# A change to a kernel

A Trainium2 kernel in raw Bass. Each change is traced through the code before it is run; then its result is given, and at the end why.

## The inputs

From the reference program:

~~~python
kernel_name = 'mk_xattn_ffn_d4_seqx_r8_7ae67a'
~~~

The reference program's inputs, by name, type and shape:

~~~text
x: float32 [8, 256, 128]
ctx_1024: float32 [8, 256, 128]
fside_BxSxS2_0: float32 [8, 256, 256]
mask_BxSxS2_bk0: bool [8, 256, 256]
mask_Bx1xSxS2_ik1: int32 [8, 1, 256, 256]
mask_Bx1xSxS2_if1: int32 [8, 1, 256, 256]
L0_xattn_position_bias: float32 [16, 256, 256]
L0_xattn_Wq: float32 [1024, 128]
L0_xattn_Wk: float32 [1024, 128]
L0_xattn_Wv: float32 [1024, 128]
L0_xattn_Wo: float32 [128, 1024]
L0_ffn_keys: float32 [16, 128]
L0_ffn_w1: float32 [16, 512, 128]
L0_ffn_b1: float32 [16, 512]
L0_ffn_w2: float32 [16, 128, 512]
L0_ffn_b2: float32 [16, 128]
L0_ffn_rw: float32 [16, 128]
L0_ffn_rb: float32 [16]
L1_xattn_Wq: float32 [128, 128]
L1_xattn_bq: float32 [128]
L1_xattn_Wk: float32 [128, 128]
L1_xattn_bk: float32 [128]
L1_xattn_Wv: float32 [128, 128]
L1_xattn_bv: float32 [128]
L1_xattn_Wo: float32 [128, 128]
L1_xattn_bo: float32 [128]
L1_ffn_gate_w: float32 [8, 128]
L1_ffn_lb_bias: float32 [8]
L1_ffn_expert_gate_w: float32 [8, 64, 128]
L1_ffn_expert_up_w: float32 [8, 64, 128]
L1_ffn_expert_down_w: float32 [8, 128, 64]
L1_ffn_shared_gate_w: float32 [128, 128]
L1_ffn_shared_up_w: float32 [128, 128]
L1_ffn_shared_down_w: float32 [128, 128]
L2_ffn_gate_w: float32 [16, 128]
L2_ffn_w1: float32 [16, 64, 128]
L2_ffn_w2: float32 [16, 128, 64]
L2_ffn_sfc1: float32 [256, 128]
L2_ffn_sfc2: float32 [256, 128]
L2_ffn_sfc3: float32 [128, 256]
L3_xattn_Wq: float32 [128, 128]
L3_xattn_bq: float32 [128]
L3_xattn_Wk: float32 [128, 128]
L3_xattn_bk: float32 [128]
L3_xattn_Wv: float32 [128, 128]
L3_xattn_bv: float32 [128]
L3_xattn_Wo: float32 [128, 128]
L3_xattn_bo: float32 [128]
L3_ffn_fast_b: float32 [16, 16]
L3_ffn_w_fc: float32 [512, 128]
L3_ffn_w_proj: float32 [128, 512]
L3_ffn_u: float32 [512, 16]
L3_ffn_v: float32 [16, 128]
L3_ffn_gate: float32 []
~~~

## The kernel

This version passes the check below. Parts that the changes do not touch are left out, as marked.

~~~python
from contextlib import ExitStack
import numpy as np
import concourse.bass as bass
from concourse import mybir
F32 = mybir.dt.float32
F16 = mybir.dt.float16
BF16 = mybir.dt.bfloat16
I32 = mybir.dt.int32
U32 = mybir.dt.uint32
U8 = mybir.dt.uint8
ALU = mybir.AluOpType
ACT = mybir.ActivationFunctionType
AX = mybir.AxisListType
P = 128
B = 8
S = 256
SB = S // P
D = 128
TILES = B * SB
CHUNK = 512
CT = CHUNK // P
CHUNKS = B * S // CHUNK
H = 16
HG = 4
GROUPS = H // HG
DH0 = 64
DH = D // H
PAIRS = H // 2
# ... lines 29 to 31 left out
EMAX = 16
FT0 = F0 // P
BIG = 1e30
FLOOR = -5e29
LIFT = 7.0
# ... lines 37 to 41 left out
    scale = base[None, :] ** (pos / 512.0)[:, None]
# ... lines 43 to 56 left out
    split = np.stack([-(row // 8 >= 2).astype(float), -(row // 8 % 2 == 1).astype(float)], 1)
# ... lines 58 to 61 left out
    rows_of = np.stack([64 * (np.arange(HG) % 2) + 32 * (np.arange(HG) // 2), 32 * np.arange(HG)])
    drop = -((p[None, :, None] >= rows_of[:, None, :]) & (p[None, :, None] < rows_of[:, None, :] + 3)).astype(float)
    drop = np.broadcast_to(drop.transpose(1, 0, 2)[:, :, :, None], (P, 2, HG, P)).reshape(P, 2 * HG, P)
    at = np.broadcast_to(np.arange(EMAX, dtype=float), (P, EMAX))
# ... lines 66 to 72 left out
        self.eng, self.sem, self.base, self.n = eng, sem, 0, 0
    def step(self, ins):
        ins.then_inc(self.sem, 1)
        self.n += 1
        return self
    def settle(self):
        self.eng.wait_ge(self.sem, self.base + self.n)
# ... lines 80 to 85 left out
def wait(eng, sem, value):
    if isinstance(value, int) and value <= 0:
        return
    eng.wait_ge(sem, value)
# ... lines 90 to 97 left out
def build(nc, io, out, upto=99):
    ctx = ExitStack()
    with ctx:
        def sem(name):
            return ctx.enter_context(nc.semaphore(name))
        psum = ctx.enter_context(nc.psum_tensor("bank", [P, 8 * 512], F32))
        bank = [psum[:, k * 512:(k + 1) * 512] for k in range(8)]
        width = 53100
        sbuf = ctx.enter_context(nc.sbuf_tensor("sbuf", [P, width], F32))
        top = [0]
        def take(shape, dt=F32):
# ... lines 109 to 120 left out
        xn_t = take([B * S])
        eye = take([P])
        eye16 = take([P], BF16)
        ones = take([P])
        drop = take([2 * HG, P], BF16)
        split = take([2])
# ... lines 127 to 129 left out
        top[0] = 36800
        far = {}
# ... lines 132 to 145 left out
        far_in = sem("far_in")
# ... lines 147 to 152 left out
        FAR_LOADS = len(far)
        x_done = sem("x_done")
        x_steps = [0]
        nonlocal_x = [0]
        programs = {"sync": [], "gpsimd": [], "scalar": [], "vector": [], "tensor": []}
        dve_chain = sem("dve_chain")
        chains = {}
        def dve(eng):
            if "v" not in chains:
                chains["v"] = Chain(eng, dve_chain)
            return chains["v"]
# ... lines 164 to 189 left out
        nrm_xt = sem("nrm_xt")
# ... lines 191 to 199 left out
        top[0] = phases
# ... lines 201 to 223 left out
        body = top[0]
        def norm(kind, need_t=True):
# ... lines 226 to 247 left out
            def pool(g):
                g.wait_ge(nrm_dve, n + 2)
                g.tensor_tensor(rstd, var, half, ALU.pow).then_inc(nrm_rstd, 1)
            def tensor(pe):
                if n == 0:
                    pe.wait_ge(const_in, 48)
                for k in range(CHUNKS):
                    pe.wait_ge(nrm_xn, CHUNKS * n + k + 1)
                    if k >= 2:
                        pe.wait_ge(nrm_xt, CHUNKS * nt + k - 1)
                    for j in range(CT):
                        last = pe.transpose(bank[k % 2][:, j * P:(j + 1) * P], xn[:, CT * k + j, :], eye)
                    last.then_inc(nrm_turned, 1)
            def scalar(act):
                for k in range(CHUNKS):
                    act.wait_ge(nrm_turned, CHUNKS * nt + k + 1)
                    act.activation(xn_t[:, k * CHUNK:(k + 1) * CHUNK], bank[k % 2][:, :], ACT.Copy).then_inc(nrm_xt, 1)
# ... lines 265 to 271 left out
        turns = [0]
        def gate(layer):
            E = (E0, E1, E2)[layer]
# ... lines 275 to 366 left out
            def scalar(act):
                act.wait_ge(g_val, base["val"] + 1)
                if layer == 1:
                    act.activation(hitw[:, :, 0:E], hit[:, :, 0:E], ACT.Exp).then_inc(g_exp, 1)
                else:
                    act.activation(wk[:, :, 0:K], wk[:, :, 0:K], ACT.Exp).then_inc(g_exp, 1)
                for k in range(CHUNKS):
                    act.wait_ge(g_turned, base["turned"] + k + 1)
                    act.activation(gates_t[0:E, k * CHUNK:(k + 1) * CHUNK], bank[4 + k][0:E, :], ACT.Copy)\
                       .then_inc(g_t, 1)
# ... lines 377 to 482 left out
        def attention(layer, need_t):
# ... lines 484 to 518 left out
            EXPS, PROBS = 2 if masked else 4, 4
# ... lines 520 to 556 left out
            VS = hd + 2
# ... lines 558 to 563 left out
            QK_JOBS = 8 if wide else 4
# ... lines 565 to 629 left out
                            for tile, kind in ((raw_m, "mask1_"), (raw_b, "bias1_")):
                                sp.dma_start(tile[:, k, :], io[kind + name][bass.ds(i * 2 + p, 1)].rearrange("b p c -> p (b c)"))\
                                  .then_inc(mask_in[p], 16)
                def contexts(i, p):
                    sp.dma_start(ctx_t[p], io["ctx_t"][:, bass.ds((i * 2 + p) * S, S)]).then_inc(ctx_in[p], 16)
# ... lines 635 to 663 left out
                def split_(g_, q, k):
                    g_.wait_ge(s["evacuated"], q.b * JOBS + k + 1)
                    to, _ = part_tiles(q, k)
                    g_.tensor_tensor(to[1], like(x32[:, k % 2, :], to[1]), to[0], ALU.subtract).then_inc(s["halved"], 1)
# ... lines 668 to 677 left out
            def tensor(pe):
# ... lines 679 to 734 left out
                def maxima(pe, q, g):
                    pe.wait_ge(s["cut"], group(q, g) * 2 + 2)
                    job = tr_job("maxima", q, g)
                    wait(pe, s["freed"], job)
                    to = bank[TR][:, 0:S // 2].bitcast(BF16)
                    for m in range(SB):
                        last = pe.transpose(to[:, m * P:(m + 1) * P], parts[:, m, :], eye16)
                    last.then_inc(s["turned"], 1)
                def weigh(pe, q, n):
# ... lines 744 to 751 left out
                    for c, (_, rows, at) in enumerate(heads_of(n)):
                        sh = shift[rows, (n // 2) % 2, :].unsqueeze(1).to_broadcast([rows.stop - rows.start, SB, S])
# ... lines 754 to 756 left out
                    for m in range(SB):
                        for k, (a, b_) in enumerate(((kh, qh), (kl, qh), (kh, ql)) if wide else ((ks, qs),)):
                            for c, (_, rows, _) in enumerate(heads_of(n)):
                                t = n if wide else n // 2
                                last = pe.matmul(bank[W_BANK[c]][:, m * S:(m + 1) * S], a[q.p][rows, t, m * P:(m + 1) * P],
                                                 b_[q.p][rows, t, :], start=False, stop=m == 1 and k == (2 if wide else 0),
                                                 skip_group_check=True)
                    last.then_inc(s["weighed"], 1)
                def mix(pe, q, n):
# ... lines 766 to 772 left out
                    for c, (h, _, _) in enumerate(heads_of(n)):
# ... lines 774 to 776 left out
                        for m in range(SB):
                            at = (c * SB + m) * VS if wide else (m * H + h) * VS
                            for t in range(SB):
                                keys = slice(c * HW + t * S + m * P, c * HW + t * S + (m + 1) * P)
                                for k, (a, b_) in enumerate(((p_high, vh), (p_high, vl), (p_low, vh))):
                                    last = pe.matmul(o[:, at:at + VS], a[:, n % PROBS, keys], b_[:, t, :],
                                                     start=first and m == 0 and t == 0 and k == 0, stop=t == 1 and k == 2,
                                                     skip_group_check=True)
# ... lines 785 to 810 left out
            def scalar(act):
# ... lines 812 to 814 left out
                def project(act, q, k):
# ... lines 816 to 819 left out
                    if wide or k >= QK_JOBS:
# ... lines 821 to 825 left out
                        scale = DH0 ** -0.5 if k < QK_JOBS and k % 2 == 0 else 1.0
                        to, src = part_tiles(q, k)
                        act.activation(like(copy, to[0]), src, ACT.Copy, scale=scale)
                        last = act.activation(to[0], src, ACT.Copy, scale=scale)
                    else:
                        pair, kind = divmod(k, 2)
                        for c in range(2):
                            m = 2 * pair + c
                            bias = (bqs if kind == 0 else bk)[:, m:m + 1]
                            last = act.activation(copy[:, c * S:(c + 1) * S], b_[:, c * S:(c + 1) * S], ACT.Identity,
                                                  bias=bias, scale=DH ** -0.5 if kind == 0 else 1.0)
                    last.then_inc(s["evacuated"], 1)
                def maxima(act, q, g):
                    act.wait_ge(s["turned"], tr_job("maxima", q, g) + 1)
                    wait(act, s["weighed"], group(q, g) * 2 - 2)
                    act.activation(shift[:, g % 2, :], bank[TR][:, 0:S // 2].bitcast(BF16), ACT.Copy)\
                       .then_inc(s["shifts"], 1)
                    act.wait_ge(s["shifts"], group(q, g) + 1)
                    act.sem_inc(s["freed"], 1)
                def expo(act, q, n):
                    at = pair_no(q, n)
                    wait(act, s["probs"], (at - EXPS + 1) * 2)
                    if masked:
                        act.wait_ge(s["biased"], at + 1)
                        act.activation(exps[:, n % EXPS, :], biased[:, n % 2, :], ACT.Exp)
                        wait(act, s["mixed"], at - PROBS + 1)
                        act.activation(p_high[:, n % PROBS, :], biased[:, n % 2, :], ACT.Exp).then_inc(s["highs"], 1)
                    else:
                        act.wait_ge(s["weighed"], at + 1)
                        act.activation(exps[:, n % EXPS, :], w_pair, ACT.Exp).then_inc(s["exps"], 1)
                def high(act, q, n):
                    at = pair_no(q, n)
# ... lines 858 to 871 left out
            def vector(v):
# ... lines 873 to 881 left out
                    v.tensor_scalar(bqs, bq, DH ** -0.5, None, ALU.mult).then_inc(s["halved"], 1)
                    v.sem_inc(s["gathered"], 1)
                def masks(v, q, k):
                    if not masked:
                        return
                    to = (add_q, add_t)[k][q.p]
# ... lines 888 to 892 left out
                    else:
                        v.wait_ge(mask_in[q.p], q.i * 64 + 64)
                        wait(v, s["masks"], q.b * 2 + k)
                        if k == 0:
                            wait(v, s["scored"], q.b * NP - NP)
                        c.step(v.tensor_scalar(low, raw_m[:, 1 - k, :], 0.0, -BIG, ALU.is_equal, ALU.mult)).settle()
                        last = v.tensor_tensor(to, low, raw_b[:, 1 - k, :], ALU.add)
                    last.then_inc(s["masks"], 1)
                def split_(v, q, k):
                    v.wait_ge(s["evacuated"], q.b * JOBS + k + 1)
                    n = (q.p * JOBS + k) % 2
                    if k == QK_JOBS:
                        to, _ = part_tiles(q, k)
                        v.tensor_tensor(to[1], like(x32[:, n, :], to[1]), to[0], ALU.subtract).then_inc(s["halved"], 1)
                        return
                    pair, kind = divmod(k, 2)
                    c.step(v.tensor_copy(high[:, n, :], x32[:, n, :])).settle()
                    if k == 0:
                        wait(v, s["weighed"], q.b * NP - NP)
                    v.scalar_tensor_tensor((qs, ks)[kind][q.p][:, 2 * pair:2 * pair + 2, :],
                                           high[:, n, :].rearrange("p (a b) -> p a b", b=S), split[:, kind:kind + 1],
                                           x32[:, n, :].rearrange("p (a b) -> p a b", b=S), ALU.mult, ALU.add)\
                     .then_inc(s["halved"], 1)
                def scores(v, q, n):
                    v.wait_ge(s["scored"], pair_no(q, n) + 1)
                    at = slice(n % 2, HG, 2) if wide else slice(2 * (n % 2), 2 * (n % 2) + 2)
                    v.tensor_reduce(row_max[:, (n // 2) % 2, :, at].rearrange("p m j -> p j m"),
                                    s_pair.rearrange("p (j m c) -> p j m c", j=2, c=S), AX.X, ALU.max).then_inc(s["maxed"], 1)
                def cut(v, q, g):
                    v.wait_ge(s["maxed"], group(q, g) * 2 + 2)
                    if not (isinstance(q.b, int) and q.b == g == 0):
                        v.wait_ge(s["turned"], 1 + (tr_job("maxima", q, g - 1) if g else tr_job("maxima", q.move(-1), GROUPS - 1)))
                    rm = row_max[:, g % 2, :, :]
                    v.tensor_scalar(part_of[:, :, :, 0], rm, FLOOR, None, ALU.max).then_inc(s["cut"], 1)
                    v.wait_ge(s["cut"], group(q, g) * 2 + 1)
                    v.scalar_tensor_tensor(part_of[:, :, :, 1], rm, FLOOR, part_of[:, :, :, 0], ALU.max, ALU.subtract)\
                     .then_inc(s["cut"], 1)
                def weigh(v, q, n):
                    if not masked:
                        return
                    at = pair_no(q, n)
                    v.wait_ge(s["weighed"], at + 1)
                    wait(v, s["highs"], at - 1)
                    if not wide and n == 0:
                        v.wait_ge(s["masks"], q.b * 2 + 2)
                    if wide:
                        if isinstance(q.b, int) and q.b == 0 and n % 2 == 0:
                            v.wait_ge(biast_in[n // 2], 16)
                        add = bias_t[:, 2 * n:2 * n + 2, :]
                    else:
                        add = add_t[q.p].unsqueeze(1).to_broadcast([P, 2, HW])
                    v.tensor_tensor(biased[:, n % 2, :].rearrange("p (j c) -> p j c", c=HW),
                                    w_pair.rearrange("p (j c) -> p j c", c=HW), add, ALU.add).then_inc(s["biased"], 1)
                def mix(v, q, n):
                    if not wide:
                        return
                    v.wait_ge(s["mixed"], pair_no(q, n) + 1)
# ... lines 950 to 952 left out
                    wait(v, s["gathered"], q.b * PAIRS + n - 1)
                    c.step(v.tensor_scalar(rd, o[:, :, :, hd], 1 / BIG, None, ALU.max)).settle()
                    c.step(v.reciprocal(rd, rd)).settle()
                    to = att[q.p].rearrange("p m (h d) -> p h m d", d=hd)[:, 2 * n:2 * n + 2]
                    v.tensor_tensor(to, o[:, :, :, 0:hd], rd.unsqueeze(3).to_broadcast([P, 2, SB, hd]), ALU.mult)\
                     .then_inc(s["gathered"], 1)
                def gather(v, q, _):
                    if wide:
                        return
                    v.wait_ge(s["mixed"], q.b * NP + NP)
                    o = bank[O_BANK[q.p]][:, 0:SB * H * VS].rearrange("p (m h c) -> p m h c", h=H, c=VS)
                    c.step(v.reciprocal(rden, o[:, :, :, hd])).settle()
                    v.tensor_tensor(att[q.p].rearrange("p m (h d) -> p m h d", d=hd), o[:, :, :, 0:hd],
                                    rden.unsqueeze(3).to_broadcast([P, SB, H, hd]), ALU.mult).then_inc(s["gathered"], 1)
                def out(v, q, _):
                    v.wait_ge(s["turned"], tr_job("out", q) + 1)
                    xs = x[:, bass.ds(q.b * SB, SB), :]
                    v.tensor_tensor(xs, bank[TR][:, 0:S].rearrange("p (t d) -> p t d", d=D), xs, ALU.add)\
                     .then_inc(x_done, 1)
                    v.wait_ge(x_done, q.b + 1 + x0)
                    v.sem_inc(s["freed"], 1)
                steps = {"masks": masks, "scores": scores, "cut": cut, "weigh": weigh,
                         "mix": mix, "gather": gather, "out": out,
                         "chained": 2 * (2 * PAIRS if wide else QK_JOBS + 1 + (2 if layer == 1 else 0))}
                if not wide:
                    steps["split"] = split_
                walk(v, steps, JOBS, c)
            programs["sync"].append(sync)
            programs["gpsimd"].append(pool)
# ... lines 982 to 987 stand in the diff
                "w16",
                "up",
                "hidden",
                "low",
                "down",
                "added",
            )}
            w_in = [sem(f"e0_w_in{p}") for p in range(2)]
            x0 = x_steps[0]
            normed = CHUNKS * turns[0]
            U = CHUNKS * FT0
            TU = 2 * U
            LAG = 4
            BUFS = 8
            LOW_AHEAD, ADDED_AHEAD = 4, 2
            SCALE = 2.0 ** 8
            x_steps[0] += E0 * CHUNKS
            top[0] = body
            w1 = [take([F0]) for _ in range(2)]
            w2 = [take([FT0 * D]) for _ in range(2)]
            b1 = [take([FT0]) for _ in range(2)]
            w1_16 = [take([2, F0], F16) for _ in range(2)]
# ... lines 1010 to 1016 left out
            def sync(sp):
                def load(i, p):
                    e = i * 2 + p
                    sp.dma_start(w1[p], io["w1"][bass.ds(e, 1)].rearrange("e p f -> p (e f)")).then_inc(w_in[p], 16)
                    sp.dma_start(w2[p], io["w2"][bass.ds(e, 1)].rearrange("e p t d -> p (e t d)")).then_inc(w_in[p], 16)
                    sp.dma_start(b1[p], io["b1"][bass.ds(e, 1)].rearrange("e p f -> p (e f)")).then_inc(w_in[p], 16)
                wait(sp, x_done, nonlocal_x[0])
# ... lines 1024 to 1029 left out
            def pool(g):
                g.sem_inc(s["low"], LOW_AHEAD)
                g.wait_ge(nrm_xt, normed)
                for k in range(CHUNKS):
                    c = slice(k * CHUNK, (k + 1) * CHUNK)
                    g.tensor_copy(x16[:, 0, c], xn_t[:, c]).then_inc(s["x16"], 1)
                    g.wait_ge(s["x16"], 2 * k + 1)
                    g.tensor_tensor(x16[:, 1, c], xn_t[:, c], x16[:, 0, c], ALU.subtract).then_inc(s["x16"], 1)
                with g.Fori(0, E0 // 2) as i:
                    for u in range(TU):
                        g.wait_ge(s["hidden"], i * TU + u + 1)
                        g.tensor_tensor(hid16[1][:, u % BUFS, :], hid[:, u % 4, :], hid16[0][:, u % BUFS, :], ALU.subtract)\
                         .then_inc(s["low"], 1)
            def tensor(pe):
                pe.wait_ge(x_done, x0)
# ... lines 1045 to 1058 left out
                def down(i, u):
                    p, f = u // U, u % FT0
                    out_no = u // FT0
                    pe.wait_ge(s["low"], i * TU + u + 1 + LOW_AHEAD)
                    if f == 0:
                        pe.wait_ge(s["added"], i * 2 * CHUNKS + out_no - 1 + ADDED_AHEAD)
                    for j in range(CT):
                        for k, (h, w) in enumerate(PASSES):
                            last = pe.matmul(bank[4 + out_no % 2][:, j * P:(j + 1) * P],
# ... lines 1068 to 1070 left out
                                             skip_group_check=True)
# ... lines 1072 to 1082 left out
            def scalar(act):
                with act.Fori(0, E0 // 2) as i:
                    for u in range(TU):
                        if u % U == 0:
                            act.wait_ge(w_in[u // U], i * 48 + 48)
                        act.wait_ge(s["up"], i * TU + u + 1)
                        act.wait_ge(s["low"], i * TU + u - 3 + LOW_AHEAD)
                        for to in (hid[:, u % 4, :], hid16[0][:, u % BUFS, :]):
                            last = act.activation(to, bank[u % 4][:, :], ACT.Gelu, bias=b1[u // U][:, u % FT0:u % FT0 + 1],
                                                  scale=1 / SCALE)
                        last.then_inc(s["hidden"], 1)
# ... lines 1094 to 1131 left out
        def feed_forward(layer, waits):
# ... lines 1133 to 1140 left out
            x0 = x_steps[0]
            normed = CHUNKS * turns[0]
            x_steps[0] += CHUNKS
            top[0] = body
            E = (0, E1, E2, 0)[layer]
# ... lines 1146 to 1150 left out
            if layer == 3:
# ... lines 1152 to 1156 left out
                scale = take([8])
                low = take([F0])
# ... lines 1159 to 1162 left out
            else:
                wg, wu, wd = (far[f"w{c}{layer}"] for c in "gud")
                spread = expert1 if layer == 1 else far["expert"]
                SCALE = 2.0 ** 8
# ... lines 1167 to 1172 left out
            def pool(g):
                g.wait_ge(nrm_xt, normed)
                for k in range(CHUNKS):
                    c = slice(k * CHUNK, (k + 1) * CHUNK)
                    g.tensor_copy(x16[:, 0, c], xn_t[:, c]).then_inc(s["x16"], 1)
                    g.wait_ge(s["x16"], 2 * k + 1)
                    g.tensor_tensor(x16[:, 1, c], xn_t[:, c], x16[:, 0, c], ALU.subtract).then_inc(s["x16"], 1)
# ... lines 1180 to 1198 left out
            def tensor(pe):
# ... lines 1200 to 1217 left out
                with pe.Fori(0, CHUNKS // 2) as i:
# ... lines 1219 to 1238 left out
                    def down(u):
# ... lines 1240 to 1243 left out
                        for j in range(CT):
                            last = pe.matmul(bank[6 + p][:, j * P:(j + 1) * P], hid[:, u % K, j * P:(j + 1) * P],
                                             wd[:, t, :], start=t == 0 and j == 0, stop=t == NT - 1,
                                             skip_group_check=True)
# ... lines 1248 to 1253 left out
            def scalar(act):
                with act.Fori(0, CHUNKS // 2) as i:
                    for u in range(2 * NT):
                        act.wait_ge(s["inner"], i * 2 * NT + u + 1)
                        act.wait_ge(s["hidden"], i * 2 * NT + u + 1)
                        act.activation(acted[:, u % K, :], bank[u % 2][:, :], ACT.Relu if layer == 3 else ACT.Silu,
                                       scale=1.0 if layer == 3 else 1 / SCALE)\
                           .then_inc(s["acted"], 1)
# ... lines 1262 to 1314 left out
            def add(v, i, p):
                v.wait_ge(s["down"], i * 2 * NT + (p + 1) * NT + K)
                xs = x[:, bass.ds((i * 2 + p) * CT, CT), :]
                v.tensor_tensor(xs, bank[6 + p][:, :].rearrange("p (t d) -> p t d", d=D), xs, ALU.add).then_inc(x_done, 1)
            def sync(sp):
                with sp.Fori(0, CHUNKS) as i:
                    wait_alone(sp, x_done, i + 1 + x0, sp_step)
                    sp.dma_start(out[:, bass.ds(i * CT, CT), :], x[:, bass.ds(i * CT, CT), :]).then_inc(stored, 16)
                sp.wait_ge(stored, 16 * CHUNKS)
# ... lines 1324 to 1330 left out
        def retention():
# ... lines 1332 to 1344 left out
            x0 = x_steps[0]
            x_steps[0] += B
            normed = CHUNKS * norms[0]
# ... lines 1348 to 1392 left out
            def sync(sp):
                wait(sp, x_done, x0)
                def load(i, p):
                    sp.dma_start(tok[p], io["ctx"][:, bass.ds((i * 2 + p) * SB, SB), :]).then_inc(c_in[p], 16)
                load(0, 0)
                load(0, 1)
                with sp.Fori(1, B // 2) as i:
                    for p in range(2):
                        wait_alone(sp, s["state"], i * 2 + p - 1, sp_step)
                        wait_alone(sp, s["spread"], i * 2 + p - 1, sp_step)
                        load(i, p)
            def pool(g):
                g.wait_ge(x_done, x0)
                for p in range(2):
                    g.memset(v_own[p], 0.0).then_inc(s["ready"], 1)
            def tensor(pe):
# ... lines 1409 to 1415 left out
                def scores(pe, q, u):
                    t, g = divmod(u, GROUPS)
                    if u == 0:
                        pe.wait_ge(s["spread"], q.b + 1)
                    wait(pe, s["masked"], q.b * UNITS + u - 1)
                    pe.matmul(bank[u % 2][:, :], k_t[q.p][:, t * P:(t + 1) * P],
                              q_own[q.p][:, HG * g:HG * g + HG, t * P:(t + 1) * P], start=True, stop=True)\
                      .then_inc(s["scored"], 1)
                def mix(pe, q, u):
                    t, g = divmod(u, GROUPS)
                    pe.wait_ge(s["masked"], q.b * UNITS + u + 1)
                    if u == 0:
                        wait(pe, x_done, q.b - 1 + x0)
                    for j in range(HG):
                        h = HG * g + j
                        last = pe.matmul(bank[4 + q.p][:, t * P:(t + 1) * P], prob[:, u % 3, j, :],
                                         v_own[q.p][:, t, h * D:(h + 1) * D], start=u == 0 and j == 0,
                                         stop=g == GROUPS - 1 and j == HG - 1 and t == 0, skip_group_check=True)
                    last.then_inc(s["mixed"], 1)
                def state(pe, q, _):
                    pe.wait_ge(s["rotated"], q.b + 1)
                    wait(pe, s["kept"], q.b)
                    pe.matmul(bank[3][:, 0:P], qk[q.p][:, 1, 0, :], tok[q.p][:, 0, :], start=True, stop=True)\
                      .then_inc(s["state"], 1)
                def inter(pe, q, _):
                    pe.wait_ge(s["kept"], q.b + 1)
                    pe.matmul(bank[4 + q.p][:, P:2 * P], q_t[q.p][:, P:2 * P], kept, start=False, stop=True,
                              skip_group_check=True).then_inc(s["output"], 1)
                walk_r(pe, {"turn": turn_pe, "scores": scores, "mix": mix, "state": state, "inter": inter})
            def scalar(act):
                act.wait_ge(far_in, 16 * FAR_LOADS)
                act.wait_ge(s["ready"], 2)
                def turn_act(act, q, _):
                    act.wait_ge(s["turned"], q.b + 1)
                    wait(act, s["output"], q.b - 1)
# ... lines 1451 to 1459 left out
            def vector(v):
                c = dve(v)
                v.wait_ge(far_in, 16 * FAR_LOADS)
                v.wait_ge(nrm_xn, normed)
                def rotate(v, q, _):
                    v.wait_ge(c_in[q.p], q.i * 16 + 16)
                    wait(v, s["state"], q.b - 1)
                    for k in range(2):
                        src = tok[q.p] if k else xn[:, bass.ds(q.b * SB, SB), :]
                        pair = src.rearrange("p t (n two) -> p t n two", two=2)
# ... lines 1470 to 1476 left out
                def scores(v, q, u):
                    v.wait_ge(s["scored"], q.b * UNITS + u + 1)
                    wait(v, s["mixed"], q.b * UNITS + u - 2)
                    v.tensor_tensor(prob[:, u % 3], bank[u % 2][:, :].rearrange("p (h c) -> p h c", c=P),
                                    far["causal"].unsqueeze(1).to_broadcast([P, HG, P]), ALU.mult).then_inc(s["masked"], 1)
                def state(v, q, _):
                    v.wait_ge(s["state"], q.b + 1)
                    wait(v, s["output"], q.b)
                    v.tensor_tensor(kept, bank[3][:, 0:P], far["block"], ALU.mult).then_inc(s["kept"], 1)
                def add(v, q, _):
                    v.wait_ge(s["output"], q.b + 1)
                    xs = x[:, bass.ds(q.b * SB, SB), :]
                    v.tensor_tensor(xs, bank[4 + q.p][:, 0:S].rearrange("p (t d) -> p t d", d=D), xs, ALU.add)\
                     .then_inc(x_done, 1)
                walk_r(v, {"rotate": rotate, "scores": scores, "state": state, "add": add, "chained": 4}, c)
            programs["sync"].append(sync)
            programs["gpsimd"].append(pool)
            programs["tensor"].append(tensor)
            programs["scalar"].append(scalar)
            programs["vector"].append(vector)
        def sublayers():
            norm(0)
            attention(0, turns[0])
            yield
            nonlocal_x[0] = x_steps[0]
            programs["sync"].append(far_sync)
            norm(1)
# ... lines 1504 to 1510 stand in the diff
            yield
            norm(4, need_t=False)
            retention()
            yield
            norm(5)
# ... lines 1516 to 1522 stand in the diff
            yield
        for n, _ in enumerate(sublayers()):
            if n + 1 == upto:
                break
        block = ctx.enter_context(nc.Block())
        @block.sync
        def _(sp):
            for part in programs["sync"]:
                part(sp)
        @block.gpsimd
        def _(g):
            for part in programs["gpsimd"]:
                part(g)
        @block.scalar
        def _(act):
            for part in programs["scalar"]:
                part(act)
        @block.vector
        def _(v):
            for part in programs["vector"]:
                part(v)
# ... lines 1544 to 1547 left out
def laid_out(a):
# ... lines 1549 to 1554 left out
    r["mask0_t"] = f["mask_BxSxS2_bk0"].transpose(0, 2, 1)
    r["mask1_q"] = f["mask_Bx1xSxS2_ik1"][:, 0]
    r["mask1_t"] = r["mask1_q"].transpose(0, 2, 1)
    r["bias1_q"] = f["fside_BxSxS2_0"]
    r["bias1_t"] = r["bias1_q"].transpose(0, 2, 1)
    r["bias0_q"] = f["L0_xattn_position_bias"]
    r["bias0_t"] = r["bias0_q"].transpose(0, 2, 1)
    for n in ("mask0_q", "mask0_t", "mask1_q", "mask1_t", "bias1_q", "bias1_t"):
        r[n] = r[n].reshape(B, SB, P, S).transpose(0, 2, 1, 3).reshape(B, P, SB * S)
    for n in ("bias0_q", "bias0_t"):
        r[n] = r[n].reshape(H, SB, P, S).transpose(2, 0, 1, 3).reshape(P, H, SB * S)
    for n, c in (("wq0", "q"), ("wk0", "k"), ("wv0", "v")):
        r[n] = f[f"L0_xattn_W{c}"].T
    r["wo0"] = f["L0_xattn_Wo"].T.reshape(PAIRS, P, D).transpose(1, 0, 2)
    r["keys_t"], r["rw_t"] = f["L0_ffn_keys"].T, f["L0_ffn_rw"].T
    r["rb"], r["b2"] = f["L0_ffn_rb"][None], f["L0_ffn_b2"]
    r["w1"] = f["L0_ffn_w1"].transpose(0, 2, 1)
    r["b1"] = f["L0_ffn_b1"].reshape(E0, FT0, P).transpose(0, 2, 1)
    r["w2"] = f["L0_ffn_w2"].transpose(0, 2, 1).reshape(E0, FT0, P, D).transpose(0, 2, 1, 3)
    rows = (HG * np.arange(GROUPS)[:, None, None] + np.arange(HG)[None, :, None]) * DH + np.arange(32)[None, None] % DH
    rows = rows.reshape(GROUPS, P)
    for n in (1, 3):
# ... lines 1577 to 1584 stand in the diff
        w = np.concatenate([f[f"L1_ffn_expert_{c}_w"].reshape(E1 // 2, P, D), f[f"L1_ffn_shared_{c}_w"][None]])
        r[n] = w.transpose(2, 0, 1)
    w = np.concatenate([f["L1_ffn_expert_down_w"].transpose(0, 2, 1).reshape(E1 // 2, P, D),
                        f["L1_ffn_shared_down_w"].T[None]])
    r["wd1"] = w.transpose(1, 0, 2)
    r["gate2"] = f["L2_ffn_gate_w"].T
    w = np.concatenate([f["L2_ffn_w1"].reshape(E2 // 2, P, D), f["L2_ffn_sfc1"].reshape(2, P, D)])
    r["wg2"] = w.transpose(2, 0, 1)
    r["wu2"] = f["L2_ffn_sfc2"].reshape(2, P, D).transpose(2, 0, 1)
    w = np.concatenate([f["L2_ffn_w2"].transpose(0, 2, 1).reshape(E2 // 2, P, D), f["L2_ffn_sfc3"].T.reshape(2, P, D)])
    r["wd2"] = w.transpose(1, 0, 2)
    r["w_fc"] = f["L3_ffn_w_fc"].reshape(4, P, D).transpose(1, 0, 2)
    r["w_proj"] = f["L3_ffn_w_proj"]
    r["u_t"], r["v"], r["fast_b"] = f["L3_ffn_u"].T, f["L3_ffn_v"], f["L3_ffn_fast_b"]
    r["gate"] = np.broadcast_to(f["L3_ffn_gate"].reshape(1, 1), (P, 1))
    for n, c in shape_constants().items():
        r[n] = c.astype(np.float32)
    for n in ("at", "expert", "causal", "own", "block", "turn"):
        r[n] = r.pop("c_" + n)
    r["turn"] = r["turn"].reshape(P, -1)
    return {n: np.ascontiguousarray(v) for n, v in r.items()}
def kernel(**inputs):
# ... lines 1607 to 1610 left out
    io = {n: nc.dram_tensor(n, a.shape, mybir.dt.from_np(a.dtype), kind="ExternalInput").ap()
# ... lines 1612 to 1616 left out
~~~

## The check

Each version is built for the chip and then run in the instruction-level simulator with its race detector on. The run must end, and the outputs must be finite and agree with the reference within bounds. A version can fail by a data race, a semaphore race, a deadlock, NaN or inf, wrong values, a read of memory that it has not written, or a refusal by the build. The simulator fills memory that was never written with NaN and refuses most reads of bytes that still belong to an earlier tile. The race detector takes semaphore waits and drains, with what follows from them, as order. Queue order serves between TensorE's matmuls and transposes, except in the row-tile case below; on another engine it does not order a compute instruction's write after an earlier compute instruction's read, whatever the distance. It also counts as data races, when nothing orders them, two engines on one PSUM bank and 32-partition quadrant, reads included; two matmuls from different row tiles of one tiling mode into one bank and quadrant; and two Pool instructions in which different Q7 cores both read or both write the same 16 partitions, the cores being counted from each operand's start partition. A wait on an engine's compute instruction covers its earlier compute instructions. Most reads of SBUF or PSUM bytes last written under another tensor's name are refused, padding included.

## Change 1, to the kernel above

~~~diff
--- before.py
+++ after.py
@@ -982,6 +982,342 @@
             programs["tensor"].append(tensor)
             programs["scalar"].append(scalar)
             programs["vector"].append(vector)
+        def narrow_attention(layer, normed):
+            masked = layer == 1
+            L = f"n{layer}_"
+            s = {k: sem(L + k) for k in (
+                "projected",
+                "evacuated",
+                "cast",
+                "halved",
+                "scored",
+                "maxed",
+                "cut",
+                "turned",
+                "shifts",
+                "weighed",
+                "biased",
+                "exps",
+                "mixed",
+                "rden",
+                "normed",
+                "outed",
+                "masks",
+                "ready",
+                "low",
+            )}
+            ctx_in = [sem(L + f"ctx_in{p}") for p in range(2)]
+            mask_in = [sem(L + f"mask_in{p}") for p in range(2)]
+            x0 = x_steps[0]
+            x_steps[0] += B
+            HW = 2 * S
+            JOBS, QK = 5, 4
+            PER_BATCH, AHEAD = PAIRS, 3
+            EXPS = 4
+            S_BANK, W_BANK, O_BANK, PR, TR = (0, 1), (2, 3), (4, 5), 6, 7
+            s_pair, w_pair = psum[:, 0:2 * HW], psum[:, 2 * HW:4 * HW]
+            top[0] = body
+            ctx_t = [take([S]) for _ in range(2)]
+            x32 = take([2, HW])
+            high = take([2, HW], F16)
+            qs = [take([GROUPS, S], F16) for _ in range(2)]
+            ks = [take([GROUPS, S], F16) for _ in range(2)]
+            VW = GROUPS * (HG * 32 + DH)
+            val = [take([SB, VW]) for _ in range(2)]
+            tens = take([GROUPS, 32])
+            exps = take([EXPS, 2 * HW])
+            biased = take([2, 2 * HW]) if masked else None
+            row_max = take([2, SB, HG])
+            parts = take([SB, P], BF16)
+            part_of = parts.rearrange("p m (j r) -> p m j r", r=32)
+            shift = take([2, S], BF16)
+            rden = take([S])
+            att_t = take([S])
+            bqs = take([HG])
+            if masked:
+                raw_m = take([2, HW], I32)
+                raw_b = take([2, HW])
+                low = take([HW])
+                add_t = [take([HW]) for _ in range(2)]
+                add_q = [take([HW], BF16) for _ in range(2)]
+            assert top[0] <= 36800
+            wq, wk0, wv, wo = (far[f"w{c}{layer}"] for c in "qkvo")
+            bq, bk, bv, bo = (far[f"b{c}{layer}"] for c in "qkvo")
+            def job_bank(b, k):
+                return bank[O_BANK[1] if b == 0 and k % 2 else PR]
+            def rows_of(n):
+                return [slice(32 * j, 32 * j + 32) for j in (2 * (n % 2), 2 * (n % 2) + 1)]
+            def sync(sp):
+                wait(sp, x_done, x0)
+                def masks(b):
+                    if masked:
+                        wait(sp, s["masks"], 2 * b)
+                        for k, name in enumerate(("t", "q")):
+                            for tile, kind in ((raw_m, "mask1_"), (raw_b, "bias1_")):
+                                sp.dma_start(tile[:, k, :], io[kind + name][b:b + 1].rearrange("b p c -> p (b c)"))\
+                                  .then_inc(mask_in[b % 2], 16)
+                def contexts(b):
+                    if b >= 2:
+                        sp.wait_ge(s["projected"], (b - 2) * JOBS + JOBS)
+                    sp.dma_start(ctx_t[b % 2], io["ctx_t"][:, b * S:b * S + S]).then_inc(ctx_in[b % 2], 16)
+                for b in range(B):
+                    contexts(b)
+                    masks(b)
+            def pool(g):
+                g.wait_ge(x_done, x0)
+                for p in range(2):
+                    g.memset(val[p], 0.0).then_inc(s["ready"], 1)
+                def split_(b, k):
+                    g.wait_ge(s["evacuated"], b * JOBS + k + 1)
+                    n = k % 2
+                    g.tensor_copy(high[:, n, :], x32[:, n, :]).then_inc(s["cast"], 1)
+                    g.wait_ge(s["cast"], b * QK + k + 1)
+                    if k == 0:
+                        wait(g, s["weighed"], PER_BATCH * (b - 1))
+                    pair, kind = divmod(k, 2)
+                    g.scalar_tensor_tensor((qs, ks)[kind][b % 2][:, 2 * pair:2 * pair + 2, :],
+                                           high[:, n, :].rearrange("p (a b) -> p a b", b=S), split[:, kind:kind + 1],
+                                           x32[:, n, :].rearrange("p (a b) -> p a b", b=S), ALU.mult, ALU.add)\
+                     .then_inc(s["halved"], 1)
+                for k in range(QK):
+                    split_(0, k)
+                for b in range(1, B):
+                    for k in range(QK):
+                        split_(b, k)
+            def tensor(pe):
+                pe.wait_ge(far_in, 16 * FAR_LOADS)
+                pe.wait_ge(nrm_xt, normed)
+                def project(b, k):
+                    if b == 0:
+                        wait(pe, s["evacuated"], k - 1)
+                    elif k == 0 and b >= 3:
+                        pe.wait_ge(x_done, x0 + b - 2)
+                    else:
+                        pe.wait_ge(s["evacuated"], b * JOBS + k)
+                    if k == 0:
+                        pe.wait_ge(ctx_in[b % 2], b // 2 * 16 + 16)
+                    to = job_bank(b, k)
+                    xt = xn_t[:, b * S:b * S + S]
+                    ct = ctx_t[b % 2]
+                    if k < QK:
+                        pair, kind = divmod(k, 2)
+                        for c in range(2):
+                            last = pe.matmul(to[:, c * S:(c + 1) * S], (wq, wk0)[kind][:, 2 * pair + c, :],
+                                             ct if kind else xt, start=True, stop=True)
+                    else:
+                        for t in range(SB):
+                            o = to[:, t * P:(t + 1) * P]
+                            pe.matmul(o, ct[:, t * P:(t + 1) * P], wv, start=True, stop=False)
+                            last = pe.matmul(o, ones[0:1, :], bv[0:1, :], start=False, stop=True)
+                    last.then_inc(s["projected"], 1)
+                def scores(u):
+                    b, n = divmod(u, PER_BATCH)
+                    wait(pe, s["maxed"], u)
+                    if n % 4 == 0:
+                        pe.wait_ge(s["halved"], b * QK + n // 2 + 2)
+                    for m in range(SB):
+                        for c, rows in enumerate(rows_of(n)):
+                            last = pe.matmul(bank[S_BANK[c]][:, m * S:(m + 1) * S], qs[b % 2][rows, n // 2, m * P:(m + 1) * P],
+                                             ks[b % 2][rows, n // 2, :], start=m == 0, stop=m == 1 and not masked,
+                                             skip_group_check=True)
+                    if masked:
+                        if n == 0:
+                            pe.wait_ge(s["masks"], 2 * b + 1)
+                        for c in range(2):
+                            last = pe.matmul(bank[S_BANK[c]][:, :], eye16, add_q[b % 2], start=False, stop=True,
+                                             skip_group_check=True)
+                    last.then_inc(s["scored"], 1)
+                def maxima(Q):
+                    pe.wait_ge(s["cut"], 2 * Q + 2)
+                    wait(pe, s["shifts"], Q)
+                    to = bank[TR][:, 0:S // 2].bitcast(BF16)
+                    for m in range(SB):
+                        last = pe.transpose(to[:, m * P:(m + 1) * P], parts[:, m, :], eye16)
+                    last.then_inc(s["turned"], 1)
+                def weigh(u):
+                    b, n = divmod(u, PER_BATCH)
+                    wait(pe, s["biased" if masked else "exps"], u)
+                    if n % 2 == 0:
+                        pe.wait_ge(s["shifts"], u // 2 + 1)
+                    for c, rows in enumerate(rows_of(n)):
+                        sh = shift[rows, (u // 2) % 2, :].unsqueeze(1).to_broadcast([32, SB, S])
+                        pe.matmul(bank[W_BANK[c]][:, :], drop[rows, HG + rows.start // 32, :], sh, start=True, stop=False,
+                                  skip_group_check=True)
+                    for m in range(SB):
+                        for c, rows in enumerate(rows_of(n)):
+                            last = pe.matmul(bank[W_BANK[c]][:, m * S:(m + 1) * S], ks[b % 2][rows, n // 2, m * P:(m + 1) * P],
+                                             qs[b % 2][rows, n // 2, :], start=False, stop=m == 1, skip_group_check=True)
+                    last.then_inc(s["weighed"], 1)
+                def mix(Q, part):
+                    b, g = divmod(Q, GROUPS)
+                    if part == 0:
+                        pe.wait_ge(s["exps"], 2 * Q + 2)
+                    if g == part == 0:
+                        pe.wait_ge(s["evacuated"], b * JOBS + JOBS)
+                        wait(pe, s["normed"], b - 1)
+                    for m in range(SB):
+                        for j in range(HG):
+                            at = g * (HG * 32 + DH) + 32 * j
+                            lhs = tens[:, g, :] if part else val[b % 2][:, m, at:at + 32]
+                            at = (j % 2) * HW + m * S
+                            last = pe.matmul(bank[O_BANK[b % 2]][32 * j:32 * j + 32, part * S:part * S + S], lhs,
+                                             exps[:, (2 * Q + j // 2) % EXPS, at:at + S], start=g == part == m == 0,
+                                             stop=g == GROUPS - 1 and m == SB - 1, skip_group_check=True)
+                    last.then_inc(s["mixed"], 1)
+                def out(b):
+                    pe.wait_ge(s["normed"], b + 1)
+                    if b + 2 < B:
+                        pe.wait_ge(s["evacuated"], (b + 2) * JOBS + JOBS)
+                    elif b:
+                        pe.wait_ge(x_done, x0 + b)
+                    for m in range(SB):
+                        o = bank[PR][:, m * P:(m + 1) * P]
+                        pe.matmul(o, att_t[:, m * P:(m + 1) * P], wo, start=True, stop=False)
+                        last = pe.matmul(o, ones[0:1, :], bo[0:1, :], start=False, stop=True)
+                    last.then_inc(s["outed"], 1)
+                for k in range(JOBS):
+                    project(0, k)
+                for u in range(AHEAD):
+                    scores(u)
+                    if u == 1:
+                        maxima(0)
+                for u in range(B * PER_BATCH):
+                    b, n = divmod(u, PER_BATCH)
+                    weigh(u)
+                    if n % 2 and u // 2 + 1 < B * GROUPS:
+                        maxima(u // 2 + 1)
+                    if u + AHEAD < B * PER_BATCH:
+                        scores(u + AHEAD)
+                    if u >= 2:
+                        mix(u // 2 - 1, n % 2)
+                    if b + 1 < B and n < JOBS:
+                        project(b + 1, n)
+                    if b and n == 5:
+                        out(b - 1)
+                for part in range(2):
+                    mix(B * GROUPS - 1, part)
+                out(B - 1)
+            def scalar(act):
+                act.wait_ge(far_in, 16 * FAR_LOADS)
+                act.wait_ge(s["ready"], 4)
+                def project(b, k):
+                    act.wait_ge(s["projected"], b * JOBS + k + 1)
+                    src = job_bank(b, k)
+                    if k < QK:
+                        wait(act, s["halved"], b * QK + k - 1)
+                        pair, kind = divmod(k, 2)
+                        for c in range(2):
+                            bias = (bqs if kind == 0 else bk)[:, 2 * pair + c:2 * pair + c + 1]
+                            last = act.activation(x32[:, k % 2, c * S:(c + 1) * S], src[:, c * S:(c + 1) * S], ACT.Identity,
+                                                  bias=bias, scale=DH ** -0.5 if kind == 0 else 1.0)
+                    else:
+                        wait(act, s["mixed"], 2 * GROUPS * (b - 1))
+                        for t in range(SB):
+                            last = act.activation(
+                                val[b % 2][:, t, :].rearrange("p (g c) -> p g c", g=GROUPS)[:, :, 0:HG * 32]
+                                .rearrange("p g (j c) -> p g j c", c=32)[:, :, :, 0:DH],
+                                src[:, t * D:(t + 1) * D].rearrange("p (g j d) -> p g j d", j=HG, d=DH), ACT.Copy)
+                    last.then_inc(s["evacuated"], 1)
+                def maxima(Q):
+                    act.wait_ge(s["turned"], Q + 1)
+                    wait(act, s["weighed"], 2 * (Q - 1))
+                    act.activation(shift[:, Q % 2, :], bank[TR][:, 0:S // 2].bitcast(BF16), ACT.Copy).then_inc(s["shifts"], 1)
+                def expo(u):
+                    if u >= EXPS:
+                        act.wait_ge(s["mixed"], 2 * (u // 2 - 1))
+                    act.wait_ge(s["biased" if masked else "weighed"], u + 1)
+                    act.activation(exps[:, u % EXPS, :], biased[:, u % 2, :] if masked else w_pair, ACT.Exp)\
+                       .then_inc(s["exps"], 1)
+                for k in range(JOBS):
+                    project(0, k)
+                maxima(0)
+                for u in range(B * PER_BATCH):
+                    b, n = divmod(u, PER_BATCH)
+                    if masked and n % 2 and u // 2 + 1 < B * GROUPS:
+                        maxima(u // 2 + 1)
+                    expo(u)
+                    if not masked and n % 2 and u // 2 + 1 < B * GROUPS:
+                        maxima(u // 2 + 1)
+                    if b + 1 < B and n < JOBS:
+                        project(b + 1, n)
+            def vector(v):
+                c = dve(v)
+                v.wait_ge(far_in, 16 * FAR_LOADS)
+                c.step(v.memset(parts, 0.0)).settle()
+                c.step(v.memset(part_of[:, :, :, 2], -LIFT)).settle()
+                v.tensor_scalar(bqs, bq, DH ** -0.5, None, ALU.mult).then_inc(s["ready"], 1)
+                c.step(v.memset(tens, 0.0)).settle()
+                for g in range(GROUPS):
+                    last = v.memset(tens[:, g, DH * g:DH * g + DH], 1.0)
+                last.then_inc(s["ready"], 1)
+                def masks(b, k):
+                    v.wait_ge(mask_in[b % 2], b // 2 * 64 + 64)
+                    wait(v, s["scored"] if k == 0 else s["biased"], PER_BATCH * (b - 1))
+                    to = (add_q, add_t)[k][b % 2]
+                    c.step(v.tensor_scalar(low, raw_m[:, 1 - k, :], 0.0, -BIG, ALU.is_equal, ALU.mult)).settle()
+                    v.tensor_tensor(to, low, raw_b[:, 1 - k, :], ALU.add).then_inc(s["masks"], 1)
+                def scores(u):
+                    v.wait_ge(s["scored"], u + 1)
+                    at = slice(2 * (u % 2), 2 * (u % 2) + 2)
+                    v.tensor_reduce(row_max[:, (u // 2) % 2, :, at].rearrange("p m j -> p j m"),
+                                    s_pair.rearrange("p (j m c) -> p j m c", j=2, c=S), AX.X, ALU.max).then_inc(s["maxed"], 1)
+                def cut(Q):
+                    v.wait_ge(s["maxed"], 2 * Q + 2)
+                    wait(v, s["turned"], Q)
+                    rm = row_max[:, Q % 2, :, :]
+                    v.tensor_scalar(part_of[:, :, :, 0], rm, FLOOR, None, ALU.max).then_inc(s["cut"], 1)
+                    v.wait_ge(s["cut"], 2 * Q + 1)
+                    v.scalar_tensor_tensor(part_of[:, :, :, 1], rm, FLOOR, part_of[:, :, :, 0], ALU.max, ALU.subtract)\
+                     .then_inc(s["cut"], 1)
+                def weigh(u):
+                    v.wait_ge(s["weighed"], u + 1)
+                    wait(v, s["exps"], u - 1)
+                    if u % PER_BATCH == 0:
+                        v.wait_ge(s["masks"], u // PER_BATCH * 2 + 2)
+                    v.tensor_tensor(biased[:, u % 2, :].rearrange("p (j c) -> p j c", c=HW),
+                                    w_pair.rearrange("p (j c) -> p j c", c=HW),
+                                    add_t[u // PER_BATCH % 2].unsqueeze(1).to_broadcast([P, 2, HW]), ALU.add)\
+                     .then_inc(s["biased"], 1)
+                def norm_out(b):
+                    v.wait_ge(s["mixed"], 2 * GROUPS * (b + 1))
+                    o = bank[O_BANK[b % 2]]
+                    v.reciprocal(rden, o[:, S:2 * S]).then_inc(s["rden"], 1)
+                    v.wait_ge(s["rden"], b + 1)
+                    wait(v, s["outed"], b)
+                    v.tensor_tensor(att_t, o[:, 0:S], rden, ALU.mult).then_inc(s["normed"], 1)
+                def out(b):
+                    v.wait_ge(s["outed"], b + 1)
+                    xs = x[:, b * SB:(b + 1) * SB, :]
+                    v.tensor_tensor(xs, bank[PR][:, 0:S].rearrange("p (t d) -> p t d", d=D), xs, ALU.add)\
+                     .then_inc(x_done, 1)
+                if masked:
+                    for k in range(2):
+                        masks(0, k)
+                for u in range(AHEAD):
+                    scores(u)
+                    if u == 1:
+                        cut(0)
+                for u in range(B * PER_BATCH):
+                    b, n = divmod(u, PER_BATCH)
+                    if masked:
+                        weigh(u)
+                    if u + AHEAD < B * PER_BATCH:
+                        scores(u + AHEAD)
+                        if (u + AHEAD) % 2:
+                            cut((u + AHEAD) // 2)
+                    if masked and b + 1 < B and n in (4, 6):
+                        masks(b + 1, n // 2 - 2)
+                    if b and n == 2:
+                        norm_out(b - 1)
+                    if b and n == 6:
+                        out(b - 1)
+                norm_out(B - 1)
+                out(B - 1)
+            programs["sync"].append(sync)
+            programs["gpsimd"].append(pool)
+            programs["tensor"].append(tensor)
+            programs["scalar"].append(scalar)
+            programs["vector"].append(vector)
         def experts0(gated):
             s = {k: sem("e0_" + k) for k in (
                 "x16",
@@ -1504,7 +1840,7 @@
             experts0(gate(0))
             yield
             norm(2)
-            attention(1, turns[0])
+            narrow_attention(1, CHUNKS * turns[0])
             yield
             norm(3)
             feed_forward(1, [(g_t, gate(1)), (g_const, 2)])
@@ -1516,7 +1852,7 @@
             feed_forward(2, [(g_t, gate(2))])
             yield
             norm(6)
-            attention(3, turns[0])
+            narrow_attention(3, CHUNKS * turns[0])
             yield
             norm(7)
             feed_forward(3, [(nrm_xt, CHUNKS * turns[0])])
@@ -1577,8 +1913,9 @@
         for c in "qk":
             r[f"w{c}{n}"] = f[f"L{n}_xattn_W{c}"].T[:, rows]
             r[f"b{c}{n}"] = f[f"L{n}_xattn_b{c}"][rows].T
+        r[f"wv{n}"] = f[f"L{n}_xattn_Wv"].T
+        r[f"wo{n}"] = f[f"L{n}_xattn_Wo"].T.reshape(GROUPS, HG, DH, D).transpose(1, 0, 2, 3).reshape(D, D)
         for c in "vo":
-            r[f"w{c}{n}"] = f[f"L{n}_xattn_W{c}"].T
             r[f"b{c}{n}"] = f[f"L{n}_xattn_b{c}"][None]
     r["gate1"], r["lb1"] = f["L1_ffn_gate_w"].T, f["L1_ffn_lb_bias"][None]
     for n, c in (("wg1", "gate"), ("wu1", "up")):
~~~

### Trace

1. Hunks.
 - Hunk one adds `narrow_attention`. It takes its own semaphores `n{layer}_…`, tiles from `body`, and banks 0/1 (scores), 2/3 (weigh), 4/5 (outputs), 6 (projections, out) and 7 (transposes). `low` is one tile `[HW]`, `raw_m`/`raw_b` are single, and `add_q`/`add_t` are doubled.
 - Hunks two and three call it for layers 1 and 3 with `CHUNKS * turns[0]`.
 - Hunk four lays out `wv` plainly and reorders `wo` rows to (j, g, d).

2. Is bank 6 safe between projections and the output product? `project(0,k)` alternates banks 6 and 5 and waits `evacuated >= k-1`, so the job two before has been emptied. `project(3,0)`, issued at b=2, n=0, waits `x_done >= x0+1`, which is the add of `out(0)`. `out(0)`, at b=1, n=5, waits `evacuated >= 15`, so `project(2,4)` is out. `out(6)` waits `x_done >= x0+6`, and `out(7)` waits `x0+7`. The bank always has one owner.

3. Do row tiles meet in a score bank? `rows_of(0)` is rows 0-31 and 32-63, going to banks 0 and 1 respectively; `rows_of(1)` is rows 64 and 96. Each bank sees one 32-row tile per unit, and `wait(pe, s["maxed"], u)` puts the vector's read of unit u-1 between units. `weigh` does the same through `biased` or `exps`, and its `drop`/`shift` product uses the same rows as its key product. No two row tiles share a bank unordered.

4. Slots of the rings.
 - `exps` has 4: `expo(4)` waits `mixed >= 2`, which is `mix(0,0)` and `mix(0,1)`, issued at u=2 and u=3. It closes.
 - `x32` and `high` have 2: scalar `project(b,k)` waits `halved >= 4b+k-1`, so the job two before has been read. Pool's cast waits on that evacuation.
 - `val` has 2: the k=4 job waits `mixed >= 8(b-1)`, all of batch b-2.
 - `row_max`: `cut(Q)` waits its own first increment, covering the preceding cut before the slot comes round.
 - `rden`: `out(b-1)` waits `outed`, behind `normed >= b`, before `norm_out(b)` overwrites it.

5. Does the start-up lock? PE `scores(0)` waits `halved >= 2` and `masks >= 1`. Vector runs `masks(0,0)` and `masks(0,1)` before any `scores`, needing only `mask_in[0] >= 64`, four loads on sync. At u=5, `scores(8)` waits `masks >= 3`, and vector issued `masks(1,0)` at u=4. `maxima(u//2+1)` at odd u follows `cut`, issued at the previous even u. The last batch skips projections and masks. Nothing circular.

6. The single tile `low`. In `masks(b,k)`:
 `wait(v, s["scored"] if k == 0 else s["biased"], PER_BATCH * (b - 1))`
 `c.step(v.tensor_scalar(low, …)).settle()`
 `v.tensor_tensor(to, low, raw_b[:, 1 - k, :], ALU.add).then_inc(s["masks"], 1)`
 Who orders the write of `low` for k=1 after the `tensor_tensor` read for k=0? For b=0, vector runs them back to back: `for k in range(2): masks(0, k)`. At k=1 the `mask_in[0] >= 64` wait is already met and names DMAs only. The other wait has value 8·(0-1) = -8, and `wait` returns for values at or below 0. The `settle()` for k=1 comes after the write, and the one for k=0 came before the read. So nothing waits for `masks >= 1`.
 The older `masks` carried `wait(v, s["masks"], q.b * 2 + k)` at exactly this place; it is missing here. By the check, queue order on Vector does not order a write after an earlier read. The pair is open in layer 1 on every run.

7. Is it open later too? `masks(1,0)` runs at u=4. `weigh(6)` on vector waits `weighed >= 7`, and PE's `weigh(6)` comes after `scores(8)` with `masks >= 3`. So `masks(1,1)`, after `weigh(6)`, is ordered. The next batch's k=0 follows a `weigh` that waited `masks >= 2b+2`. Only the prologue pair lacks a wait.

8. Do the numbers come out right? Scalar writes values through `(g c)` with c = 136, at column 136g + 32j + d, for d in 0..7. `mix` reads `at = g * (HG * 32 + DH) + 32 * j`, 32 columns from 136g + 32j. The values therefore sit in columns 0..7 of the window for every g. The denominator `tens[:, g, 8g:8g+8]` sits in columns 8g..8g+7. For g=2, j=1 the window starts at 304, the values land in output rows 32-39, and the denominators in rows 48-55.
 All four groups' numerators thus add up in rows 32j..32j+7, and the other rows of each quadrant get zero. `wo`, reordered to row 32j+8g+d, expects them apart. `att_t` is finite, since each denominator is a positive sum, but wrong. That is a value fault in layers 1 and 3, seen at the final comparison.

9. The accumulation flags in `mix`: `start` is true for each j at g = part = m = 0. By the Trainium skill's PSUM page, the clear covers the bank on the quadrant written. Each j has its own quadrant, and the part 1 columns then overwrite at their first write. No group destroys another.

10. Weighing: two faults stand. The unordered overwrite of `low` in `masks(0, 1)` is certain under the stated ordering rule and is met early in layer 1, during the run. The misplaced value columns would show only when outputs are compared. The forecast is a data race on `low`, with wrong values behind it.

Verdict before the run: it fails with a data race (chance of passing: 3 in 100).

### Result

The version was refused by the build.

~~~text
ValueError: I-806: Engine Pool is invalid for TensorScalarPtr instruction. Must be DVE. A scalar_tensor_tensor runs only on the Vector engine (DVE), and the compiler refuses the program. Use nc.vector.scalar_tensor_tensor
  line 1868, in build: @block.gpsimd
  line 1871, in _: part(g)
  line 1083, in pool: split_(0, k)
  line 1078, in split_: g.scalar_tensor_tensor((qs, ks)[kind][b % 2][:, 2 * pair:2 * pair + 2, :],
~~~

## Trying a fix

The refusal names `g.scalar_tensor_tensor` in `split_(0, k)`: change 1 moved the split from Vector to Pool, but kept an instruction that only Vector runs. The trace checked its waits and not its engine. Pool can do the same work in two `tensor_tensor` steps. As `split` holds 0 or -1, the product of `x32` and the broadcast column, rounded to F16, equals `high` times `split`; adding `x32` completes it. Moving the work to Vector would undo the Pool assignment and reorder its queue. Two faults stand behind the refusal, as steps 6 and 8 found. `masks(0, 1)` overwrites `low` unordered, so it needs `masks >= 2 * b + k`. The values need row 32j+8g+d: the data column is 136g+32j+d, so the `mix` window must start at 128g+32j, which the DH padding in `VW` allows.

~~~diff
--- before.py
+++ after.py
@@ -1071,12 +1071,13 @@
                     g.wait_ge(s["evacuated"], b * JOBS + k + 1)
                     n = k % 2
-                    g.tensor_copy(high[:, n, :], x32[:, n, :]).then_inc(s["cast"], 1)
+                    pair, kind = divmod(k, 2)
+                    g.tensor_tensor(high[:, n, :], x32[:, n, :], split[:, kind:kind + 1].to_broadcast([P, HW]), ALU.mult)\
+                     .then_inc(s["cast"], 1)
                     g.wait_ge(s["cast"], b * QK + k + 1)
                     if k == 0:
                         wait(g, s["weighed"], PER_BATCH * (b - 1))
-                    pair, kind = divmod(k, 2)
-                    g.scalar_tensor_tensor((qs, ks)[kind][b % 2][:, 2 * pair:2 * pair + 2, :],
-                                           high[:, n, :].rearrange("p (a b) -> p a b", b=S), split[:, kind:kind + 1],
-                                           x32[:, n, :].rearrange("p (a b) -> p a b", b=S), ALU.mult, ALU.add)\
+                    g.tensor_tensor((qs, ks)[kind][b % 2][:, 2 * pair:2 * pair + 2, :],
+                                    high[:, n, :].rearrange("p (a b) -> p a b", b=S),
+                                    x32[:, n, :].rearrange("p (a b) -> p a b", b=S), ALU.add)\
                      .then_inc(s["halved"], 1)
                 for k in range(QK):
@@ -1158,5 +1159,5 @@
                     for m in range(SB):
                         for j in range(HG):
-                            at = g * (HG * 32 + DH) + 32 * j
+                            at = g * HG * 32 + 32 * j
                             lhs = tens[:, g, :] if part else val[b % 2][:, m, at:at + 32]
                             at = (j % 2) * HW + m * S
@@ -1254,4 +1255,5 @@
                     v.wait_ge(mask_in[b % 2], b // 2 * 64 + 64)
                     wait(v, s["scored"] if k == 0 else s["biased"], PER_BATCH * (b - 1))
+                    wait(v, s["masks"], 2 * b + k)
                     to = (add_q, add_t)[k][b % 2]
                     c.step(v.tensor_scalar(low, raw_m[:, 1 - k, :], 0.0, -BIG, ALU.is_equal, ALU.mult)).settle()
~~~

Pool now issues only `tensor_tensor` in `split_`, with the same `cast` and `halved` counts. The `low` wait names an increment already issued earlier on Vector, so it cannot lock. Each 32-column window holds one head's values at offset 8g and zeros elsewhere, ending at column 512 of 544. The broadcast of one column on Pool and the bodies of PE, Scalar and Vector, not yet reached by the build, carry the remaining risk. A pass is likelier than not. Chance of passing: 77 in 100.

The patched version passed the check.

The pass confirms that Pool accepts the two `tensor_tensor` calls and that the three mends together give right values; the patched version was not run on a chip. The patch cures the refusal and keeps the split on Pool. No run tested the `low` wait or the `mix` window alone. That wait is needed for `masks(0, 1)`; in later batches it names increments that are already ordered, so it gives up nothing there. The unused `"low"` semaphore of `narrow_attention` could go.

## Why change 1 failed

An instruction has to exist on the engine that issues it, whatever its waits. The refusal itself states that rule for this one. The Trainium skill's GPSIMD page describes `tensor_copy` and `tensor_tensor` work on that engine, and the patch uses only `tensor_tensor` in `split_`. Before the change these lines were safe because the narrow query and key split was issued as `v.scalar_tensor_tensor`, while the printed Pool `split_` used `g.tensor_tensor` alone.

The refusal stops the build before any run, so it hid the race and the value fault of steps 6 and 8. Neither was seen to fail; both rest on the trace's reading of the code.

On a chip. The build refuses this version, so no program exists and nothing reaches a chip.

The trace in hindsight. No step visited the Pool instructions as instructions. Step 4 took up `x32` and `high` and said "Pool's cast waits on that evacuation", which is true of the order, but the next call on `g` was assumed to exist on that engine. The printed kernel gave the hint: each printed `scalar_tensor_tensor` there is called as `v.`, so the move to `g` was new and needed a legality check.

Step 10 ranked the race first; a refusal at build comes before any run. Its count of two faults was one short, and the data race of the verdict is not how the version failed. Steps 6 and 7 recount correctly: for b=0, k=1 the value -8 makes `wait` return, and only that pair is open. Step 8 recounts too: 136·2 + 32 = 304, rows 32-39 against 48-55. The patched version mends both findings, though no run shows either failing.

To carry over. When a change moves an instruction to another engine, check first that the new engine has that instruction. Here `scalar_tensor_tensor` is refused on Pool, and two `tensor_tensor` calls did the same work.
